# A change to a kernel

A Trainium2 kernel in raw Bass. Each change is traced through the code before it is run; then its result is given, and at the end why.

## The inputs

The reference program's inputs, by name, type and shape:

~~~text
L0_attn_hidden_states: float32 [8, 256, 256]
L0_attn_Wq: float32 [256, 256]
L0_attn_Wk: float32 [64, 256]
L0_attn_Wv: float32 [64, 256]
L0_attn_Wo: float32 [256, 256]
L0_ffn_gate_w: float32 [16, 256]
L0_ffn_expert_bias: float32 [16]
L0_ffn_w1: float32 [16, 256, 176]
L0_ffn_w2: float32 [16, 176, 256]
L0_ffn_w3: float32 [16, 256, 176]
L0_ffn_sw1: float32 [256, 352]
L0_ffn_sw2: float32 [352, 256]
L0_ffn_sw3: float32 [256, 352]
L0_c: float32 [8, 256]
L0_wmod: float32 [256, 1536]
~~~

## The kernel

This version passes the check below. Parts that the changes do not touch are left out, as marked.

~~~python
from contextlib import ExitStack
import math
import numpy as np
import concourse.bass as bass
from concourse import mybir
ALU = mybir.AluOpType
ACT = mybir.ActivationFunctionType
AX = mybir.AxisListType
F32 = mybir.dt.float32
F32R = mybir.dt.float32r
BF16 = mybir.dt.bfloat16
U32 = mybir.dt.uint32
I32 = mybir.dt.int32
P = 128
B, S, HID = 8, 256, 256
QT = S // P
NT = B * QT
KC = HID // P
H, KV, D = 8, 2, 32
REP = H // KV
QKV = (H + 2 * KV) * D
NG = H + 2 * KV
WINDOW = 64
SOFTCAP = 30.0
Q_SCALE = 256.0
THETA = 1000000.0
SCORE_TO_TANH = Q_SCALE / float(np.sqrt(np.float32(D))) / SOFTCAP
MASKED_P = float(np.exp(np.float32(-SOFTCAP)))
LN_EPS, QK_EPS = 1e-5, 1e-6
E, INTER, TOPK, G, TOPK_G = 16, 176, 4, 4, 2
EG = E // G
SHARED = 2
NE = E + SHARED
HA = 112
HB = INTER - HA
HW = INTER + HB
FAR = 1e30
W13, W2A, W2B = KC * 2 * INTER, HID, HID
O2A, O2B = W13, W13 + W2A
O13L, O2AL = W13 + W2A + W2B, 2 * W13 + W2A + W2B
RAW = W13 + W2A + W2B
WE = RAW + W13 + W2A
EARLY = 7
ROW = HID + 2 * E
CAP = P + NT * P
# ... lines 46 to 58 stand in the diff
K1, K0, SC = 128, 192, 320
PC = 384
def constants():
    inv = (1.0 / np.float32(THETA) ** (np.arange(0, D, 2, dtype=np.float32) / np.float32(D))).astype(np.float32)
    freqs = np.arange(S, dtype=np.float32)[:, None] * inv[None, :]
    cos, sin = np.cos(freqs).astype(np.float32), np.sin(freqs).astype(np.float32)
    rope = np.stack([np.concatenate([cos, cos], 1), np.concatenate([-sin, sin], 1)], 1)
    rope = rope.reshape(QT, P, 2, D).transpose(1, 2, 0, 3)
    lower = (np.arange(G)[None, :] < np.arange(G)[:, None]).astype(np.float32)
    key, col = np.arange(P)[:, None], np.arange(SC)[None, :]
    key, query = np.where(col < K1, key + P, key), np.where(col < K1, col + P, col - K1)
    allowed = (key <= query) & (key > query - WINDOW)
    p = np.arange(P)
    wide = lambda x: np.ascontiguousarray(np.broadcast_to(np.asarray(x, np.float32).reshape(1, -1), (P, np.size(x))))
    fill = P * np.arange(E)
    fill[0] = -1
    return {
        "mask": np.where(allowed, 0.0, -1e5).astype(np.float32),
        "rope": np.ascontiguousarray(rope),
        "ident": np.eye(P, dtype=np.float32),
        "before": (p[:, None] < p[None, :]).astype(np.float32),
        "small": np.concatenate([
            wide(lower),
            wide(np.arange(E)),
            wide(CAP * np.arange(E) + P),
            wide(fill),
            (TOPK * (np.arange(NT)[None, :] * P + p[:, None])).astype(np.float32),
            (TOPK * NT * P + np.arange(TILES)[None, :] * P + p[:, None]).astype(np.float32),
            p[:, None].astype(np.float32),
            (p[:, None] - P).astype(np.float32),
            (P * p[:, None]).astype(np.float32),
        ], 1),
    }
SMALL = {}
for _name, _n in (("lower", G * G), ("iota", E), ("base", E), ("fill", E), ("tok", NT), ("spare", TILES), ("row", 1), ("behind", 1), ("rows", 1)):
    SMALL[_name] = slice(sum(x.stop - x.start for x in SMALL.values()), sum(x.stop - x.start for x in SMALL.values()) + _n)
SMALL_N = sum(x.stop - x.start for x in SMALL.values())
GROUPS = [(0, 4), (4, 4), (8, 2), (10, 2), (12, 2), (14, 2)]
LAST = len(GROUPS) - 1
SPLIT_IN = {-1: (0, 1), 0: (2, 3), 1: (4, 5), 2: (6,)}
CHOSEN = {3: 0, 5: 1, 6: 2, 7: 3}
SENT = {4: (0, 1), 5: (2, 3), 6: (4, 5)}
TWO_HT, TWO_Y = 6, 3
ROUTE1 = ("sig biased gmax ggt geq geqm ggt rank gfar*2 maskg masked top*N idx*N idxf onehot picked pick cum*N "
          "wsel wsum*2 cw id2 id3 ids")
ROUTE2 = "place place_k slot_f slots"
TABLES = "edge upto count filled tiles origin upto_end end past origin mine own_row own_e cols*2 tables*3 pad masks"
WORKED = {}
_total = 1
for _m in range(len(GROUPS) + 1):
    for _step in (ROUTE1 + " " + ROUTE2 if _m <= LAST else TABLES).split():
# ... lines 110 to 113 left out
def build(nc, a, out):
    with ExitStack() as whole:
        def sb(name, shape, dt=F32, ctx=whole):
            return ctx.enter_context(nc.sbuf_tensor(name, shape, dt))
        def sem(name):
            return whole.enter_context(nc.semaphore(name))
        mod_rows = nc.dram_tensor("mod_rows", [B, 4, HID], F32, kind="Internal").ap()
        x1d = nc.dram_tensor("x1d", [NT, P, HID], F32, kind="Internal").ap()
        rows_d = nc.dram_tensor("rows_d", [SLOT_ROWS, ROW], F32, kind="Internal").ap()
        y_d = nc.dram_tensor("y_d", [Y_ROWS, HID], F32, kind="Internal").ap()
        hrow = sb("hrow", [P, NT, ROW])
        gate_t = hrow[:, :, HID:HID + E]
        ident = sb("ident", [P, P])
        slots = sb("slots", [P, NT, TOPK], U32)
        raw = sb("raw", [P, 2, RAW])
        shared = sb("w_shared", [P, SHARED, WE], F32R)
# ... lines 130 to 134 left out
        r = named({
            "small": sb("small", [P, SMALL_N]), "bias": sb("bias", [P, E]), "before": sb("before", [P, P], BF16),
            "ones": sb("ones", [P, P], BF16), "cum": sb("cum", [P, NT + 1, E], BF16), "slots": slots,
            "worked": sem("r_worked"), "small_in": sem("r_small_in"), "before_set": sem("r_before_set"), "ones_set": sem("r_ones_set"),
            "counted": sem("r_counted"), "placed": sem("r_placed"), "sent": [sem(f"r_sent{b}") for b in range(B)],
        })
        low = sb("w_low", [P, EARLY - SHARED, WE])
        stage = {n: nc.alloc_sbuf_tensor_at(f"w_stage{n}", [P, RAW], F32, offset=address(nc, low) + 4 * (n - SHARED) * WE)
                 for n in sorted(set(STAGED.values())) if n > 0}
        routed = nc.alloc_sbuf_tensor_at("w_routed", [P, E, WE], F32R, offset=address(nc, low))
        w = named({
            "raw": raw, "shared": shared, "routed": routed, "stage": stage,
            "raw_in": {place: sem(f"w_raw_in{j}") for j, place in enumerate(sorted(set(PLACE_OF.values())))},
            "high": sem("w_high"), "low_p": sem("w_low_p"), "low_d": sem("w_low_d"), "low_b": sem("w_low_b"),
        })
        attention(nc, a, out, mod_rows, x1d, rows_d, y_d, hrow, gate_t, ident, t, w, r)
def address(nc, tensor):
    return nc.lookup_mloc(tensor).addr
def home(w, n):
    return w.shared[:, n] if n < SHARED else w.routed[:, n - SHARED]
def unsplit(w, n):
    place = PLACE_OF[n]
    return w.raw[:, -1 - place] if place < 0 else w.stage[place][:]
def split_done(eng, w, n):
    eng.wait_ge(w.low_d if n in LOW_DVE else w.low_p, LOWS[n])
    eng.wait_ge(w.low_b, n + 1)
def load_raw(eng, a, w, n):
    if BEFORE[n] is not None:
        split_done(eng, w, BEFORE[n])
# ... lines 164 to 177 left out
def after(eng, sem, count):
    if not (isinstance(count, int) and count <= 0):
        eng.wait_ge(sem, count)
def attention(nc, a, out, mod_rows, x1d, rows_d, y_d, hrow, gate_t, ident, tab, w, r):
    with ExitStack() as ctx:
        def sb(name, shape, dt=F32):
            return ctx.enter_context(nc.sbuf_tensor(name, shape, dt))
        def sem(name):
            return ctx.enter_context(nc.semaphore(name))
# ... lines 187 to 221 left out
        assert 2 * REP * PC == KC * 6 * HID
# ... lines 223 to 232 left out
        gated, xhat2, scaled2, h2t = (late[:, j] for j in range(4))
# ... lines 234 to 240 left out
        behind = address(nc, w.routed) + 4 * E * WE
        sb("gap", [P, (behind - address(nc, placed)) // 4 - 2 * QT * E])
# ... lines 243 to 245 left out
        ht = sb("ht", [P, KC, S])
        hth = sb("hth", [P, KC, S], F32R)
        htl = sb("htl", [P, KC, S], F32R)
        rcos = sb("rcos", [P, QT, (H + KV) * D])
        g = scratch(sb, 2 * QT)
        sc_ps = ctx.enter_context(nc.psum_tensor("sc_ps", [P, REP, 512], F32))
# ... lines 252 to 254 left out
        s = named({n: sem(n) for n in (
# ... lines 256 to 260 left out
            "stats2_done mv2_done var2_eps rstd2_done xhat2_done scaled2_done h2_done h2_t h2t_done logits_mm gate_done").split()})
        LOADS = [range(0, 1), range(1, 2), range(2, 4), range(4, 6), range(6, 8)]
        x_in = [sem(f"x_in{j}") for j in range(len(LOADS))]
        mod_in = [sem(f"mod_in{p}") for p in range(2)]
        STATS = {-1: range(2, 5), 0: range(5, 8)}
        f = experts(nc, a, out, mod_rows, x1d, rows_d, y_d, hrow, ident, tab, w, r, g, sc_ps, qkv_ps, tp, pv, sem, s)
# ... lines 267 to 271 left out
        def _(sp):
# ... lines 273 to 279 left out
            def load_mod(b, p):
                if not (isinstance(b, int) and b < 2):
                    sp.wait_ge(s.h2_done, b - 1)
                src = mod_rows[bass.ds(b, 1), 0:3].rearrange("o r h -> o (r h)").to_broadcast([P, 3 * HID])
# ... lines 284 to 299 left out
            sp.dma_start(mod_rows.rearrange("b r h -> b (r h)"), rows.rearrange("b r h -> b (r h)")).then_inc(s.rows_stored, 16)
# ... lines 301 to 303 left out
            def store_x1(b):
                sp.wait_ge(s.x1_done, b + 1)
                sp.dma_start(x1d[b * QT:(b + 1) * QT].rearrange("t p h -> p t h"), x1[:, b * QT:(b + 1) * QT]).then_inc(s.written, 16)
# ... lines 307 to 310 left out
            for b in range(2, B):
                if b + 4 < EARLY + 2:
# ... lines 313 to 324 left out
        def _(pool):
# ... lines 326 to 334 left out
            def rotate_sin(b):
# ... lines 336 to 338 left out
                for t in range(QT):
                    src = qkv[:, b % 2, t, 0:(H + KV) * D].rearrange("p (g d) -> p g d", d=D)
                    dst = rsin[:, t].rearrange("p (g d) -> p g d", d=D)
                    for lo, frm in ((0, half), (half, 0)):
                        tab = rope[:, 1, t, lo:lo + half].unsqueeze(1).to_broadcast([P, H + KV, half])
                        pool.tensor_tensor(dst[:, :, lo:lo + half], src[:, :, frm:frm + half], tab, ALU.mult).then_inc(s.rsin_done, 1)
# ... lines 345 to 349 left out
            def normed_v(b, p):
                after(pool, s.pv_mm, 2 * b - 2)
                pool.wait_ge(s.rn_done, (b + 1) * QT)
                for t in range(QT):
                    pool.tensor_tensor(
                        v[:, p, t, :, 0:D], qkv[:, p, t, (H + KV) * D:].rearrange("p (g d) -> p g d", d=D),
                        rn[:, t * NG + H + KV:(t + 1) * NG].unsqueeze(2).to_broadcast([P, KV, D]), ALU.mult).then_inc(s.v_done, 1)
            def step(b, ahead, lead, here, lag):
# ... lines 358 to 364 left out
                if b in SENT:
                    for t in SENT[b][:-1]:
                        send_rows(pool, r, rows_d, hrow, t)
# ... lines 368 to 380 left out
                if b in SENT:
                    send_rows(pool, r, rows_d, hrow, SENT[b][-1])
# ... lines 383 to 385 left out
            def drain():
                for t in range(6, 10):
                    send_rows(pool, r, rows_d, hrow, t)
                second_rstd(B - 2)
                send_rows(pool, r, rows_d, hrow, 10)
                second_rstd(B - 1)
                for t in range(11, NT):
                    send_rows(pool, r, rows_d, hrow, t)
# ... lines 394 to 397 left out
        def _(act):
# ... lines 399 to 405 left out
            def modulated(b):
# ... lines 407 to 409 left out
                for c in range(KC):
                    scale, shift = (mod_cols[:, 2 * r + c, bass.ds(b, 1)] for r in (1, 0))
                    act.activation(ht[:, c], tp[:, c], ACT.Identity, scale=scale, bias=shift).then_inc(s.ht_done, 1)
                    act.activation(hth[:, c], tp[:, c], ACT.Identity, scale=scale, bias=shift).then_inc(s.hth_done, 1)
# ... lines 414 to 532 left out
        def _(dve):
# ... lines 534 to 537 left out
            dve.tensor_scalar(ct_tanh[:], ct_tanh[:], 0.5, 0.5, ALU.mult, ALU.add).then_inc(s.ct_silu_done, 1)
            dve.wait_ge(s.ct_silu_done, 1)
            dve.tensor_tensor(ct_silu[:], ct_tanh[:], ct[:], ALU.mult).then_inc(s.ct_silu_done, 1)
            def columns():
# ... lines 542 to 544 left out
                dve.tensor_scalar(mod_cols[:, 2:4], cols[:, 2:4], 1.0, None, ALU.add).then_inc(s.cols_done, 1)
            def layernorm1_stats(b):
# ... lines 547 to 555 left out
                dve.tensor_scalar(veps[:, part], mv[:, part, 1], LN_EPS, None, ALU.add).then_inc(s.var_eps, 1)
            def layernorm1_apply(b):
                after(dve, s.xhat_t, b)
                dve.wait_ge(s.rstd_done, b + 1)
                for t in range(QT):
                    dve.tensor_scalar(xhat[:, t], x1[:, bass.ds(b * 2 + t, 1)].rearrange("p o h -> p (o h)"), mv[:, b * QT + t, 0:1], rstd[:, b * QT + t:b * QT + t + 1],
                                      ALU.subtract, ALU.mult).then_inc(s.xhat_done, 1)
            def rotate_cos(b):
                dve.wait_ge(s.qkv_done, b + 1)
                for t in range(QT):
                    tab = rope[:, 0, t].unsqueeze(1).to_broadcast([P, H + KV, D])
                    dve.tensor_tensor(rcos[:, t].rearrange("p (g d) -> p g d", d=D), qkv[:, b % 2, t, 0:(H + KV) * D].rearrange("p (g d) -> p g d", d=D),
                                      tab, ALU.mult).then_inc(s.rcos_done, 1)
            def centre(b):
# ... lines 570 to 572 left out
                dve.tensor_tensor(qkv[:, b % 2, :, 0:(H + KV) * D], rcos[:], rsin[:], ALU.add).then_inc(s.rot_done, 1)
                dve.wait_ge(s.rot_done, b + 1)
                dve.tensor_reduce(sums[:], groups, AX.X, ALU.add).then_inc(s.sums_done, 1)
                dve.wait_ge(s.sums_done, b + 1)
                dve.scalar_tensor_tensor(out=groups, in0=sums[:].unsqueeze(2).to_broadcast([P, QT * NG, D]), scalar=-1.0 / D, in1=groups,
                                         op0=ALU.mult, op1=ALU.add).then_inc(s.centered, 1)
            def mean_square(b):
                dve.wait_ge(s.squared, b + 1)
                dve.tensor_reduce(sumsq[:], squares[:].rearrange("p t (g d) -> p (t g) d", d=D), AX.X, ALU.add).then_inc(s.sumsq_done, 1)
                dve.wait_ge(s.sumsq_done, b + 1)
                dve.tensor_scalar(meansq[:], sumsq[:], 1.0 / D, QK_EPS, ALU.mult, ALU.add).then_inc(s.rn_eps, 1)
            def normed_qk(b):
                after(dve, s.q_t, b)
                after(dve, s.k_t, b)
                for t in range(QT):
                    dve.wait_ge(s.rn_done, b * QT + t + 1)
                    for c in range(KV):
                        dve.tensor_scalar(kn[:, t, c], qkv[:, b % 2, t, (H + c) * D:(H + c + 1) * D].unsqueeze(1).to_broadcast([P, REP, D]),
                                          rn[:, t * NG + H + c:t * NG + H + c + 1], None, ALU.mult).then_inc(s.k_done, 1)
                    dve.tensor_tensor(qn[:, t].rearrange("p (g d) -> p g d", d=D), qkv[:, b % 2, t, 0:H * D].rearrange("p (g d) -> p g d", d=D),
                                      rn[:, t * NG:t * NG + H].unsqueeze(2).to_broadcast([P, H, D]), ALU.mult).then_inc(s.q_done, 1)
            def normalise(b, g):
# ... lines 595 to 602 left out
                dve.tensor_tensor(attn[:, :, g * REP * D:(g + 1) * REP * D].rearrange("p t (h d) -> p t h d", d=D), o[:, :, :, 0:D],
                                  rden[:].unsqueeze(3).to_broadcast([P, QT, REP, D]), ALU.mult).then_inc(s.attn_done, 1)
            def residual(b, p):
                dve.wait_ge(s.wo_mm, b + 1)
                dve.wait_ge(mod_in[p], 8 * (b - p) + 16)
                dve.tensor_tensor(gated, qkv_ps[:, 1].rearrange("p (t h) -> p t h", t=QT), mod[:, p, 0:1].to_broadcast([P, QT, HID]), ALU.mult)\
# ... lines 609 to 611 left out
                dve.tensor_tensor(x1_b, gated, x1_b, ALU.add).then_inc(s.x1_done, 1)
            def layernorm2(b):
# ... lines 614 to 622 left out
                dve.tensor_scalar(veps2[:], mv2[:, :, 1], LN_EPS, None, ALU.add).then_inc(s.var2_eps, 1)
            def normed2(b):
                after(dve, s.scaled2_done, b)
                dve.wait_ge(s.rstd2_done, b + 1)
                for t in range(QT):
                    dve.tensor_scalar(xhat2[:, t], x1[:, bass.ds(b * 2 + t, 1)].rearrange("p o h -> p (o h)"), mv2[:, t, 0:1], rstd2[:, t:t + 1],
                                      ALU.subtract, ALU.mult).then_inc(s.xhat2_done, 1)
            def modulate(b, p):
                dve.wait_ge(s.xhat2_done, (b + 1) * QT)
                dve.tensor_tensor(scaled2, xhat2, mod[:, p, 2:3].to_broadcast([P, QT, HID]), ALU.mult).then_inc(s.scaled2_done, 1)
                dve.wait_ge(s.scaled2_done, b + 1)
                dve.tensor_tensor(hrow[:, b * QT:(b + 1) * QT, 0:HID], scaled2, mod[:, p, 1:2].to_broadcast([P, QT, HID]), ALU.add).then_inc(s.h2_done, 1)
            def split_h(b):
# ... lines 636 to 638 left out
                dve.tensor_tensor(htl[:], ht[:], hth[:].bitcast(F32), ALU.subtract).then_inc(s.htl_done, 1)
            def step(b, ahead, lead, here, lag):
# ... lines 641 to 656 left out
                if b in CHOSEN:
                    dve.wait_ge(s.gate_done, b - 1)
                    choose(dve, r, g, hrow, CHOSEN[b])
# ... lines 660 to 672 left out
                if b == -1:
                    dve.wait_ge(s.rows_copied, 2)
                    dve.tensor_scalar(rows[:, 2], rows[:, 2], 1.0, None, ALU.add).then_inc(s.rows_done, 1)
                    gates = rows[:, 0:4:3]
                    dve.tensor_scalar(rows_neg, gates, -1.0, None, ALU.mult).then_inc(s.rows_gates, 1)
# ... lines 678 to 680 left out
                    dve.tensor_scalar(rows_sign, rows_sign, 2.0, -1.0, ALU.mult, ALU.add).then_inc(s.rows_gates, 1)
                    dve.wait_ge(s.rows_gates, 4)
                    dve.scalar_tensor_tensor(out=gates, in0=rows_neg, scalar=0.25, in1=rows_sign, op0=ALU.max, op1=ALU.mult).then_inc(s.rows_done, 1)
# ... lines 684 to 706 left out
            def drain(unit):
# ... lines 708 to 710 left out
                choose(dve, r, g, hrow, LAST - 2)
# ... lines 712 to 728 left out
                choose_groups(dve, r, g, hrow, LAST - 1)
# ... lines 730 to 732 left out
                choose_experts(dve, r, g, hrow, LAST - 1)
                unit(4)
                choose_weights(dve, r, g, hrow, LAST - 1)
# ... lines 736 to 739 left out
                choose_groups(dve, r, g, hrow, LAST)
                unit(6)
                choose_experts(dve, r, g, hrow, LAST)
                unit(7)
                choose_weights(dve, r, g, hrow, LAST)
# ... lines 745 to 756 left out
        def _(pe):
# ... lines 758 to 764 left out
            def split3(out_ap, xh, xl, wh, wl):
                n = len(xh)
                for k in range(n):
                    pe.matmul(out_ap, xh[k], wh[k], start=(k == 0), stop=False)
                    pe.matmul(out_ap, xh[k], wl[k], start=False, stop=False)
                    mm = pe.matmul(out_ap, xl[k], wh[k], start=False, stop=(k == n - 1))
# ... lines 771 to 784 left out
            def project(b):
# ... lines 786 to 792 left out
                for t in range(QT):
                    mm = split3(qkv_ps[:, t, 0:QKV], [hth[:, c, t * P:(t + 1) * P] for c in range(KC)], [htl[:, c, t * P:(t + 1) * P] for c in range(KC)],
# ... lines 795 to 832 left out
            def weigh(b, p, g):
# ... lines 834 to 847 left out
                pe.matmul(o[:, 0], masked[:], v[:, p, 1, g].unsqueeze(1).to_broadcast([P, REP, D + 1]), start=True, stop=False, skip_group_check=True)
# ... lines 849 to 854 left out
            def step(b, ahead, lead, here, lag):
# ... lines 856 to 899 left out
                if lag:
# ... lines 901 to 905 left out
                    for t in range(QT):
                        for c in range(KC):
                            mm = pe.transpose(tp[:, c, t * P:(t + 1) * P], hrow[:, (b - 1) * QT + t, c * P:(c + 1) * P], ident[:])
# ... lines 909 to 937 left out
            def turn_h2(b):
# ... lines 939 to 941 left out
                for t in range(QT):
                    for c in range(KC):
                        mm = pe.transpose(tp[:, c, t * P:(t + 1) * P], hrow[:, b * QT + t, c * P:(c + 1) * P], ident[:])
# ... lines 945 to 951 left out
            def drain(unit):
# ... lines 953 to 985 left out
                f.spread(pe)
# ... lines 987 to 991 left out
def scratch(alloc, n):
    return named({
        "sig": alloc("sig", [P, n, E], F32), "biased": alloc("biased", [P, n, E], F32), "gmax": alloc("gmax", [P, n, G], F32),
# ... lines 995 to 999 left out
        "place_k": alloc("place_k", [P, n, TOPK, E], F32), "slot_f": alloc("slot_f", [P, n, TOPK], F32),
# ... lines 1001 to 1003 left out
def choose(dve, r, g, hrow, m):
    choose_groups(dve, r, g, hrow, m)
    choose_experts(dve, r, g, hrow, m)
    choose_weights(dve, r, g, hrow, m)
def choose_groups(dve, r, g, hrow, m):
# ... lines 1009 to 1012 left out
    gate_t = hrow[:, here, HID:HID + E]
    n_gate = [P, n, G, G]
    dve.wait_ge(r.small_in, 48)
    dve.tensor_scalar(g.sig[:, 0:n], gate_t, 0.5, 0.5, ALU.mult, ALU.add).then_inc(r.worked, 1)
    dve.wait_ge(r.worked, at("sig"))
    dve.tensor_tensor(g.biased[:, 0:n], g.sig[:, 0:n], r.bias[:].unsqueeze(1).to_broadcast([P, n, E]), ALU.add).then_inc(r.worked, 1)
# ... lines 1019 to 1021 left out
    other, own = g.gmax[:, 0:n].unsqueeze(2).to_broadcast(n_gate), g.gmax[:, 0:n].unsqueeze(3).to_broadcast(n_gate)
# ... lines 1023 to 1026 left out
    dve.tensor_tensor(g.g_eq[:, 0:n], g.g_eq[:, 0:n], lower.unsqueeze(1).to_broadcast(n_gate), ALU.mult).then_inc(r.worked, 1)
    dve.wait_ge(r.worked, at("geqm"))
    dve.tensor_tensor(g.g_gt[:, 0:n], g.g_gt[:, 0:n], g.g_eq[:, 0:n], ALU.add).then_inc(r.worked, 1)
    dve.wait_ge(r.worked, at("ggt", 2))
    dve.tensor_reduce(g.rank[:, 0:n], g.g_gt[:, 0:n], AX.X, ALU.add).then_inc(r.worked, 1)
    dve.wait_ge(r.worked, at("rank"))
    dve.tensor_scalar(g.gfar[:, 0:n], g.rank[:, 0:n], float(TOPK_G), -FAR, ALU.is_ge, ALU.mult).then_inc(r.worked, 1)
    dve.tensor_scalar(g.rank[:, 0:n], g.rank[:, 0:n], float(TOPK_G), None, ALU.is_lt).then_inc(r.worked, 1)
    dve.wait_ge(r.worked, at("gfar", 2))
    spread = lambda x: x[:, 0:n].unsqueeze(3).to_broadcast([P, n, G, EG])
    b4 = g.biased[:, 0:n].rearrange("p t (g k) -> p t g k", g=G)
    dve.tensor_tensor(b4, b4, spread(g.rank), ALU.mult).then_inc(r.worked, 1)
    dve.wait_ge(r.worked, at("maskg"))
    dve.tensor_tensor(b4, b4, spread(g.gfar), ALU.add).then_inc(r.worked, 1)
    dve.wait_ge(r.worked, at("masked"))
def choose_experts(dve, r, g, hrow, m):
# ... lines 1043 to 1054 left out
    dve.tensor_tensor(g.onehot[:, 0:n], c("iota").unsqueeze(1).unsqueeze(1).to_broadcast(n_hot), g.idxf[:, 0:n].unsqueeze(3).to_broadcast(n_hot), ALU.is_equal).then_inc(r.worked, 1)
    dve.wait_ge(r.worked, at("onehot"))
    dve.tensor_reduce(g.picked[:, 0:n], g.onehot[:, 0:n].rearrange("p t k e -> p t e k"), AX.X, ALU.add).then_inc(r.worked, 1)
    dve.wait_ge(r.worked, at("picked"))
    dve.tensor_copy(g.pick[:, 0:n], g.picked[:, 0:n]).then_inc(r.worked, 1)
    for t in range(n):
        dve.tensor_tensor(r.cum[:, t0 + t + 1], r.cum[:, t0 + t], g.picked[:, t], ALU.add).then_inc(r.worked, 1)
        dve.wait_ge(r.worked, at("cum", t + 1))
def choose_weights(dve, r, g, hrow, m):
# ... lines 1064 to 1067 left out
    gate_t = hrow[:, here, HID:HID + E]
    dve.tensor_tensor(g.wsel[:, 0:n], g.picked[:, 0:n], g.sig[:, 0:n], ALU.mult).then_inc(r.worked, 1)
    dve.wait_ge(r.worked, at("wsel"))
    dve.tensor_reduce(g.wsum[:, 0:n], g.wsel[:, 0:n], AX.X, ALU.add).then_inc(r.worked, 1)
# ... lines 1072 to 1074 left out
    dve.tensor_tensor(gate_t, g.wsel[:, 0:n], g.wsum[:, 0:n].unsqueeze(2).to_broadcast([P, n, E]), ALU.mult).then_inc(r.worked, 1)
    dve.scalar_tensor_tensor(out=g.id2[:, 0:n], in0=g.onehot[:, 0:n, 2], scalar=2.0, in1=g.onehot[:, 0:n, 1], op0=ALU.mult, op1=ALU.add).then_inc(r.worked, 1)
    dve.wait_ge(r.worked, at("id2"))
    dve.scalar_tensor_tensor(out=g.id3[:, 0:n], in0=g.onehot[:, 0:n, 3], scalar=3.0, in1=g.id2[:, 0:n], op0=ALU.mult, op1=ALU.add).then_inc(r.worked, 1)
    dve.wait_ge(r.worked, at("id3"))
    dve.tensor_tensor(hrow[:, here, HID + E:ROW].bitcast(I32), g.id3[:, 0:n], c("tok")[:, here].unsqueeze(2).to_broadcast([P, n, E]), ALU.add).then_inc(r.worked, 1)
# ... lines 1081 to 1087 left out
def place_rows(dve, r, g, counted, m):
    t0, n = GROUPS[m]
    at = lambda name: WORKED[name, 1, m]
    dve.tensor_tensor(g.place[:, 0:n], counted[:, 0:n], constant(r, "base").unsqueeze(1).to_broadcast([P, n, E]), ALU.add).then_inc(r.worked, 1)
    dve.wait_ge(r.worked, at("place"))
    dve.tensor_tensor(g.place_k[:, 0:n], g.onehot[:, 0:n], g.place[:, 0:n].unsqueeze(2).to_broadcast([P, n, TOPK, E]), ALU.mult).then_inc(r.worked, 1)
    dve.wait_ge(r.worked, at("place_k"))
    dve.tensor_reduce(g.slot_f[:, 0:n], g.place_k[:, 0:n], AX.X, ALU.add).then_inc(r.worked, 1)
    dve.wait_ge(r.worked, at("slot_f"))
    dve.tensor_copy(r.slots[:, t0:t0 + n], g.slot_f[:, 0:n]).then_inc(r.worked, 1)
def send_rows(pool, r, rows_d, hrow, t):
    m = max(m for m in range(len(GROUPS)) if GROUPS[m][0] <= t)
    pool.wait_ge(r.worked, WORKED["slots", 1, m])
    for k in range(TOPK):
        pool.indirect_dma_start(rows_d, bass.IndirectOffsetOnAxis(ap=r.slots[:, t, k:k + 1], axis=0), hrow[:, t], None).then_inc(r.sent[t // QT], 16)
def experts(nc, a, out, mod_rows, x1d, rows_d, y_d, hrow, ident, tab, w, r, g, sc_ps, qkv_ps, tp, pv, sem, attn):
    XR, YR, XB, HB3 = 6, 3, 3, 2
    taken = [address(nc, w.routed) + 4 * E * WE]
    def sb(name, shape, dt=F32):
        at = taken[0]
        taken[0] += (math.prod(shape[1:]) * 4 + 31) // 32 * 32
        return nc.alloc_sbuf_tensor_at(name, shape, dt, offset=at)
    xh = sb("f_xh", [P, XB, KC, P], F32R)
    xl = sb("f_xl", [P, XB, KC, P], F32R)
    silu = sb("silu", [P, 2, INTER])
    hid = sb("hid", [P, HB3, HW])
    hth = sb("f_hth", [P, 2, 2, P], F32R)
    htl = sb("f_htl", [P, 2, 2, P], F32R)
    tables_at = taken[0]
    yout = sb("yout", [P, YR, HID])
    xin = sb("xin", [P, XR, ROW])
    to = sb("to", [P, TILES], I32)
    taken = [tables_at]
    within = lambda name, shape, dt: sb("l_" + name, shape, dt)
    upto = within("upto", [P, E, E], F32)
    count = within("count", [P, E], F32)
    filled = within("filled", [P, E, E], F32)
    tiles = within("tiles", [P, E], F32)
    origin = within("origin", [P, E], F32)
    upto_end = within("upto_end", [P, E, E], F32)
    end = within("end", [P, E], F32)
    past = within("past", [P, E + 1], F32)
    mine = within("mine", [P, E], F32)
    own_row = within("own_row", [P, E], F32)
    own_e = within("own_e", [P, E], F32)
    cols = within("cols", [P, 2], F32)
    first_row = within("first_row", [P, TILES], F32)
    assert taken[0] <= address(nc, g.sig)
    yt = nc.alloc_sbuf_tensor_at("yt", [P, NT, TOPK * HID], F32, offset=address(nc, w.routed))
    x1t = nc.alloc_sbuf_tensor_at("x1t", [P, NT, HID], F32, offset=address(nc, w.routed) + 4 * NT * TOPK * HID)
    gb = w.raw[:].rearrange("p a n -> p (a n)")[:, 0:B * HID].rearrange("p (b h) -> p b h", b=B)
    up = sc_ps[:, 0:2]
    xt_ps = qkv_ps[:, 0, 0:KC * P].rearrange("p (c q) -> p c q", c=KC)
    turned = [sc_ps[:, 2], tp[:].rearrange("p c q -> p (c q)")]
    results = [sc_ps[:, 3], qkv_ps[:, 1], pv[:]]
    counted = pv[:, 0:QT * E].rearrange("p (t e) -> p t e", e=E)
    totals = pv[:, QT * E:(QT + 1) * E]
    spread_ps = pv[:, P:P + 2 * TILES].rearrange("p (j i) -> p j i", j=2)
    def ht_bank(u):
        return (u - TWO_HT) % 2 if u >= TWO_HT else 0
    def y_bank(j):
        if j >= FIRST + TILES:
            return (j - FIRST - TILES) % 3
        return (j - TWO_Y) % 2 if j >= TWO_Y else 0
# ... lines 1152 to 1162 stand in the diff
    last = [first[j] + (SHARED if jobs[j][0] == "shared" else 1) - 1 for j in range(len(jobs))]
    N = len(units)
    COMBINE_AT = SHARED * FIRST + TILES + 6
    PUT = {}
    for t in range(FIRST, NT):
        PUT.setdefault(last[TILES + t] + 5, []).append(t)
    for t in range(FIRST):
        PUT.setdefault(COMBINE_AT + t, []).append(t)
    ORDER = [t for u in sorted(PUT) for t in PUT[u]]
    def starts(u):
        return 0 <= u < N and units[u][1] == 0
    def ends(u):
        return 0 <= u < N and last[units[u][0]] == u
    def store(sp, n, t):
        sp.wait_ge(s.stored, n + 1)
        sp.dma_start(out[t], x1t[:, t]).then_inc(out_sent, 16)
    def sync(sp):
        for n in range(EARLY + 2, NE):
            if n not in LOAD_AT.values():
                load_raw(sp, a, w, n)
        for b in range(B):
            sp.wait_ge(r.sent[b], 16 * TOPK * QT)
        sp.wait_ge(r.worked, WORKED["masks", 1, LAST + 1])
# ... lines 1186 to 1204 stand in the diff
    def gpsimd(pool):
        for i in range(TILES):
            pool.wait_ge(s.evac, FIRST + i + 1)
            pool.wait_ge(s.to, i + 1)
# ... lines 1209 to 1215 stand in the diff
    def scalar(act):
        def high_x(j):
            act.wait_ge(s.xt, j + 1)
            if j >= XB:
                act.wait_ge(s.up, last[j - XB] + 1)
            act.activation(xh[:, j % XB], xt_ps[:], ACT.Copy).then_inc(s.xh, 1)
        def gate(u):
            act.wait_ge(s.up, u + 1)
            after(act, s.hid, u - 1)
            act.activation(silu[:, u % 2], up[:, u % 2, 0:INTER], ACT.Silu).then_inc(s.silu, 1)
        def high(u):
            act.wait_ge(s.ht, u + 1)
            after(act, s.down, u - 1)
            act.activation(hth[:, u % 2].rearrange("p c q -> p (c q)"), turned[ht_bank(u)][:, 0:2 * P], ACT.Copy).then_inc(s.hth, 1)
        def evacuate(j):
            kind, t = jobs[j]
            act.wait_ge(s.down, last[j] + 1)
            if kind == "shared":
                act.wait_ge(r.sent[t // QT], 16 * TOPK * QT)
                act.activation(hrow[:, t, 0:HID], results[y_bank(j)][:, 0:HID], ACT.Copy).then_inc(s.evac, 1)
            else:
                if t >= YR:
                    act.wait_ge(y_sent[t % YR], 16 * (t // YR))
                act.activation(yout[:, t % YR], results[y_bank(j)][:, 0:HID], ACT.Copy).then_inc(s.evac, 1)
        def split_high(n):
            act.wait_ge(w.raw_in[PLACE_OF[n]], 16 * TURN[n])
            if GUEST[n] is not None:
                split_done(act, w, GUEST[n])
            act.activation(home(w, n)[:, 0:RAW], unsplit(w, n), ACT.Copy).then_inc(w.high, 1)
        def step(u):
            for n in range(EARLY, NE):
                if u == HIGH_AT[n]:
                    split_high(n)
            if u in LOAD_AT:
                load_raw(act, a, w, LOAD_AT[u])
            if starts(u + 2):
                high_x(units[u + 2][0])
            if ends(u - 4) and units[u - 4][0] < FIRST + TILES:
                evacuate(units[u - 4][0])
            if 0 <= u < N:
                gate(u)
# ... lines 1257 to 1279 stand in the diff
                combine(dve, t)
    def place_last(dve):
        dve.wait_ge(r.counted, LAST + 1)
        place_rows(dve, r, g, counted, LAST)
    at = lambda name, n=1: WORKED[name, n, LAST + 1]
    c = lambda name: constant(r, name)
    def count_tiles(dve):
        dve.memset(past[:, 0:1], 1.0).then_inc(r.worked, 1)
        n_e = [P, E, E]
        dve.tensor_tensor(upto[:], c("iota").unsqueeze(1).to_broadcast(n_e), c("iota").unsqueeze(2).to_broadcast(n_e), ALU.is_le).then_inc(r.worked, 1)
        dve.tensor_copy(count[:], totals).then_inc(r.worked, 1)
        dve.wait_ge(r.worked, at("count"))
        dve.tensor_tensor(filled[:], count[:].unsqueeze(2).to_broadcast(n_e), c("fill").unsqueeze(1).to_broadcast(n_e), ALU.is_gt).then_inc(r.worked, 1)
        dve.wait_ge(r.worked, at("filled"))
        dve.tensor_reduce(tiles[:], filled[:], AX.X, ALU.add).then_inc(r.worked, 1)
        dve.tensor_tensor(origin[:], count[:], c("base"), ALU.add).then_inc(r.worked, 1)
        dve.wait_ge(r.worked, at("tiles"))
        dve.tensor_tensor(upto_end[:], tiles[:].unsqueeze(1).to_broadcast(n_e), upto[:], ALU.mult).then_inc(r.worked, 1)
        dve.wait_ge(r.worked, at("upto_end"))
        dve.tensor_reduce(end[:], upto_end[:], AX.X, ALU.add).then_inc(r.worked, 1)
        dve.wait_ge(r.worked, at("end"))
        dve.tensor_scalar(past[:, 1:E + 1], end[:], c("row"), None, ALU.is_le).then_inc(r.worked, 1)
        dve.scalar_tensor_tensor(out=origin[:], in0=end[:], scalar=-float(P), in1=origin[:], op0=ALU.mult, op1=ALU.add).then_inc(r.worked, 1)
        dve.wait_ge(r.worked, at("past"))
        dve.tensor_tensor(mine[:], past[:, 0:E], past[:, 1:E + 1], ALU.subtract).then_inc(r.worked, 1)
        dve.wait_ge(r.worked, at("mine"))
        dve.scalar_tensor_tensor(out=own_row[:], in0=origin[:], scalar=c("rows"), in1=mine[:], op0=ALU.add, op1=ALU.mult).then_inc(r.worked, 1)
        dve.tensor_tensor(own_e[:], mine[:], c("iota"), ALU.mult).then_inc(r.worked, 1)
        dve.wait_ge(r.worked, at("own_e"))
        dve.tensor_reduce(cols[:, 0:1], own_row[:], AX.X, ALU.add).then_inc(r.worked, 1)
        dve.tensor_reduce(cols[:, 1:2], own_e[:], AX.X, ALU.add).then_inc(r.worked, 1)
    def tables(dve):
        dve.wait_ge(s.spread, 1)
        dve.tensor_copy(tab.row[:], spread_ps[0:1, 0]).then_inc(r.worked, 1)
        dve.tensor_copy(tab.expert[:], spread_ps[0:1, 1]).then_inc(r.worked, 1)
        dve.tensor_copy(first_row[:], spread_ps[:, 0]).then_inc(r.worked, 1)
        dve.wait_ge(r.worked, at("tables", 3))
        dve.scalar_tensor_tensor(out=first_row[:], in0=spread_ps[:, 1], scalar=float(CAP), in1=first_row[:], op0=ALU.mult, op1=ALU.subtract).then_inc(r.worked, 1)
        dve.wait_ge(r.worked, at("pad"))
        dve.scalar_tensor_tensor(out=tab.spare[:], in0=first_row[:], scalar=c("behind"), in1=c("spare"), op0=ALU.is_gt, op1=ALU.mult).then_inc(r.worked, 1)
    def vector(dve):
        def low_x(j):
            dve.wait_ge(s.xh, j + 1)
            dve.tensor_tensor(xl[:, j % XB], xt_ps[:], xh[:, j % XB].bitcast(F32), ALU.subtract).then_inc(s.xl, 1)
        def target(i):
            e = nc.values_load(tab.expert[0:1, i:i + 1], engines=[mybir.EngineType.DVE], min_val=0, max_val=E - 1,
                               skip_runtime_bounds_check_because="held to E - 1 when worked out")
            ids = xin[:, i % XR, bass.ds(e + (HID + E), 1)].bitcast(I32)
            dve.tensor_tensor(to[:, i:i + 1], ids, tab.spare[:, i:i + 1], ALU.bitwise_or).then_inc(s.to, 1)
            return xin[:, i % XR, bass.ds(e + HID, 1)]
        def hidden(u):
            j, _ = units[u]
            kind, i = jobs[j]
            if kind == "routed":
                dve.wait_ge(x_in[i % XR], 16 * (i // XR) + 16)
                weight = target(i)
            dve.wait_ge(s.silu, u + 1)
            after(dve, s.ht, u - 1)
            for to_cols, cols, done in ((slice(INTER, HW), slice(HA, INTER), s.dup), (slice(0, INTER), slice(0, INTER), s.hid)):
                y = up[:, u % 2, INTER + cols.start:INTER + cols.stop]
                if kind == "routed":
                    dve.scalar_tensor_tensor(out=hid[:, u % HB3, to_cols], in0=silu[:, u % 2, cols], scalar=weight, in1=y,
                                             op0=ALU.mult, op1=ALU.mult).then_inc(done, 1)
                else:
                    dve.tensor_tensor(hid[:, u % HB3, to_cols], silu[:, u % 2, cols], y, ALU.mult).then_inc(done, 1)
        def low(u):
            dve.wait_ge(s.hth, u + 1)
            dve.tensor_tensor(htl[:, u % 2].rearrange("p c q -> p (c q)"), turned[ht_bank(u)][:, 0:2 * P],
                              hth[:, u % 2].rearrange("p c q -> p (c q)").bitcast(F32), ALU.subtract).then_inc(s.htl, 1)
        def step(u):
            if starts(u + 2):
                low_x(units[u + 2][0])
            for n in range(EARLY, NE):
                if u == HIGH_AT[n] + 1:
                    if n in LOW_DVE:
                        split_low(dve, w, n)
                    split_low_b(dve, w, n)
            if 0 <= u < N:
# ... lines 1358 to 1363 stand in the diff
    def tensor(pe):
        held = {}
        def load_expert(u):
            kind, i = jobs[units[u][0]]
            if kind == "routed":
                held[u] = nc.values_load(tab.expert[0:1, i:i + 1], engines=[mybir.EngineType.PE], min_val=0, max_val=E - 1,
                                         skip_runtime_bounds_check_because="held to E - 1 when worked out")
        def weights(u):
            j, e = units[u]
            kind, i = jobs[j]
            if kind == "shared":
                return lambda rows, lo, hi: w.shared[0:rows, e, lo:hi]
            return lambda rows, lo, hi: w.routed[0:rows, bass.ds(held[u], 1), lo:hi].rearrange("p o n -> p (o n)")
        def turn_x(j):
            kind, i = jobs[j]
            if kind == "shared":
                src = hrow[:, i]
            else:
                pe.wait_ge(x_in[i % XR], 16 * (i // XR) + 16)
                src = xin[:, i % XR]
            after(pe, s.xl, j)
            for c in range(KC):
                mm = pe.transpose(xt_ps[:, c], src[:, c * P:(c + 1) * P], ident[:])
            mm.then_inc(s.xt, 1)
        def up_mm(u):
            j, _ = units[u]
            at = weights(u)
            pe.wait_ge(s.xl, j + 1)
            after(pe, s.hid, u - 1)
            if jobs[j][0] == "routed":
                n = min(jobs[j][1], E - 1) + SHARED + 1
                if n > EARLY:
                    split_done(pe, w, n - 1)
                    split_done(pe, w, n - 2)
            o = up[:, u % 2, 0:2 * INTER]
            for c in range(KC):
                wh, wl = at(P, c * 2 * INTER, (c + 1) * 2 * INTER), at(P, O13L + c * 2 * INTER, O13L + (c + 1) * 2 * INTER)
                pe.matmul(o, xh[:, j % XB, c], wh, start=(c == 0), stop=False)
                pe.matmul(o, xl[:, j % XB, c], wh, start=False, stop=False)
                mm = pe.matmul(o, xh[:, j % XB, c], wl, start=False, stop=(c == KC - 1))
            mm.then_inc(s.up, 1)
        def turn(u):
            pe.wait_ge(s.dup, u + 1)
            pe.wait_ge(s.hid, u + 1)
            after(pe, s.htl, same_before(ht_bank, u))
            to = turned[ht_bank(u)]
            pe.transpose(to[:, 0:P], hid[:, u % HB3, 0:P], ident[:])
            pe.transpose(to[:, P:2 * P], hid[:, u % HB3, HA:HW], ident[:]).then_inc(s.ht, 1)
        def down_mm(u):
# ... lines 1413 to 1415 left out
            pe.wait_ge(s.htl, u + 1)
            begin, end = first[j] == u, last[j] == u
            if begin:
                before = same_before(y_bank, j)
                after(pe, s.evac, min(before, FIRST + TILES))
                after(pe, s.taken, before - FIRST - TILES)
            o = results[y_bank(j)][:, 0:HID]
            pe.matmul(o, hth[0:HA, q, 0], at(HA, O2A, O2B), start=begin, stop=False)
            pe.matmul(o, htl[0:HA, q, 0], at(HA, O2A, O2B), start=False, stop=False)
            pe.matmul(o, hth[0:HA, q, 0], at(HA, O2AL, WE), start=False, stop=False)
            pe.matmul(o, hth[:, q, 1], at(P, O2B, RAW), start=False, stop=False)
            pe.matmul(o, htl[:, q, 1], at(P, O2B, RAW), start=False, stop=end and j < FIRST + TILES).then_inc(s.down, 1)
        def add_rows(t):
            pe.wait_ge(yt_in[t], 32)
            o = results[y_bank(TILES + t)][:, 0:HID]
            for k in range(TOPK):
                mm = pe.matmul(o, ident[:], yt[:, t, k * HID:(k + 1) * HID], start=False, stop=(k == TOPK - 1))
            mm.then_inc(s.total, 1)
        def step(u):
# ... lines 1435 to 1444 left out
            if ends(u - 5) and units[u - 5][0] >= FIRST + TILES:
# ... lines 1446 to 1451 left out
    def spread(pe):
        pe.wait_ge(r.worked, WORKED["cols", 2, LAST + 1])
        for j in range(2):
            mm = pe.matmul(spread_ps[:, j], cols[0:TILES, j:j + 1].to_broadcast([TILES, P]), ident[0:TILES, 0:TILES], start=True, stop=True)
        mm.then_inc(s.spread, 1)
    return named({"units": N, "sync": sync, "gpsimd": gpsimd, "scalar": scalar, "vector": vector, "tensor": tensor, "place_last": place_last,
                  "count_tiles": count_tiles, "tables": tables, "finish": finish, "count_last": count_last, "spread": spread})
def lay_out(i):
    f = {k: np.asarray(x) for k, x in i.items()}
    chunks = lambda w: np.ascontiguousarray(w.reshape(KC, P, -1).transpose(1, 0, 2))
    sh1 = f["L0_ffn_sw1"].reshape(HID, SHARED, INTER).transpose(1, 0, 2)
    sh3 = f["L0_ffn_sw3"].reshape(HID, SHARED, INTER).transpose(1, 0, 2)
    w1 = np.concatenate([sh1, f["L0_ffn_w1"]])
    w3 = np.concatenate([sh3, f["L0_ffn_w3"]])
    w2 = np.concatenate([f["L0_ffn_sw2"].reshape(SHARED, INTER, HID), f["L0_ffn_w2"]])
    w13 = np.concatenate([w1, w3], 2).reshape(NE, KC, P, 2 * INTER).transpose(0, 2, 1, 3).reshape(NE, P, W13)
    w2a = np.concatenate([w2[:, 0:HA], np.zeros((NE, P - HA, HID), np.float32)], 1)
# ... lines 1469 to 1481 left out
def kernel(**inputs):
# ... lines 1483 to 1486 left out
    for name, x in lay_out(inputs).items():
# ... lines 1488 to 1494 left out
~~~

## The check

Each version is built for the chip and then run in the instruction-level simulator with its race detector on. The run must end, and the outputs must be finite and agree with the reference within bounds. A version can fail by a data race, a semaphore race, a deadlock, NaN or inf, wrong values, a read of memory that it has not written, or a refusal by the build. The simulator fills memory that was never written with NaN and refuses most reads of bytes that still belong to an earlier tile.

## Change 1, to the kernel above

~~~diff
--- before.py
+++ after.py
@@ -46,13 +46,13 @@
 TILES = TOPK * NT + E
 SLOT_ROWS = E * CAP
 Y_ROWS = TOPK * NT * P + TILES * P
-FIRST = 8
+FIRST = 10
 STAGED = {9: 17, 10: 16, 11: 15, 12: 14, 15: 17, 16: -2, 17: -1}
 PLACE_OF = {n: STAGED.get(n, -1 - n % 2) for n in range(NE)}
 BEFORE = {n: max([m for m in range(n) if PLACE_OF[m] == PLACE_OF[n]], default=None) for n in range(NE)}
 GUEST = {n: max([m for m in range(n) if PLACE_OF[m] == n], default=None) for n in range(NE)}
 TURN = {n: 1 + sum(PLACE_OF[m] == PLACE_OF[n] for m in range(n)) for n in range(NE)}
-HIGH_AT = {n: 8 + 2 * (n - EARLY) for n in range(EARLY, NE)}
+HIGH_AT = {n: 10 + 2 * (n - EARLY) for n in range(EARLY, NE)}
 LOW_DVE = tuple(range(EARLY, NE))
 LOAD_AT = {HIGH_AT[BEFORE[n]] + 3: n for n in range(EARLY, NE) if BEFORE[n] in HIGH_AT}
 LOWS = {n: sum((m in LOW_DVE) == (n in LOW_DVE) for m in range(n + 1)) for n in range(NE)}
@@ -1152,11 +1152,16 @@
     def same_before(bank, n):
         return next((m + 1 for m in range(n - 1, -1, -1) if bank(m) == bank(n)), 0)
     s = named({n: sem("f_" + n) for n in (
-        "xt xh xl up silu hid dup ht hth htl down evac to total taken summed stored added1 added2 gated spread").split()})
+        "xt xh xl up silu hid dup ht hth htl down evac to total taken based stored added1 added2 spread").split()})
     x_in = [sem(f"f_x_in{j}") for j in range(XR)]
     y_sent = [sem(f"f_y_sent{j}") for j in range(YR)]
     yt_in = [sem(f"f_yt_in{t}") for t in range(NT)]
     gb_in, out_sent = sem("f_gb_in"), sem("f_out_sent")
+    x1_in = sem("f_x1_in")
+    x1b = w.raw[:].rearrange("p a n -> p (a n)")[:, B * HID:(B + 1) * HID]
+    GATES_AT = 20
+    LOAD_X1_AT = {GATES_AT + 4 + 4 * t: t for t in range(FIRST)}
+    BASE_AT = {SHARED * FIRST + i - 2: t for i, t in LOAD_X1_AT.items()}
     jobs = [("shared", t) for t in range(FIRST)] + [("routed", i) for i in range(TILES)] + [("shared", t) for t in range(FIRST, NT)]
     units = [(j, e) for j, (kind, _) in enumerate(jobs) for e in range(SHARED if kind == "shared" else 1)]
     first = [units.index((j, 0)) for j in range(len(jobs))]
@@ -1186,19 +1191,25 @@
         for i in range(TILES):
             if i >= XR:
                 sp.wait_ge(s.hid, first[FIRST + i - XR] + 1)
+            if i == GATES_AT:
+                for n in (NE - 2, NE - 1):
+                    split_done(sp, w, n)
+                for b in range(B):
+                    sp.dma_start(gb[:, b], mod_rows[b:b + 1, 3].to_broadcast([P, HID])).then_inc(gb_in, 16)
+            if i in LOAD_X1_AT:
+                t = LOAD_X1_AT[i]
+                after(sp, s.based, 2 * t)
+                sp.dma_start(x1b, x1d[t]).then_inc(x1_in, 16)
             row = nc.values_load(tab.row[0:1, i:i + 1], engines=[mybir.EngineType.SP], min_val=0, max_val=SLOT_ROWS - P,
                                  skip_runtime_bounds_check_because="sums of tiles stay inside the rows")
             sp.dma_start(xin[:, i % XR], rows_d[bass.ds(row, P)]).then_inc(x_in[i % XR], 16)
-        for n in (NE - 2, NE - 1):
-            split_done(sp, w, n)
-        for b in range(B):
-            sp.dma_start(gb[:, b], mod_rows[b:b + 1, 3].to_broadcast([P, HID])).then_inc(gb_in, 16)
         for j in range(YR):
             sp.wait_ge(y_sent[j], 16 * len(range(j, TILES, YR)))
         for t in ORDER:
             rows = y_d[t * P * TOPK:(t + 1) * P * TOPK].rearrange("(p k) h -> p (k h)", k=TOPK)
             sp.dma_start(yt[:, t], rows).then_inc(yt_in[t], 16)
-            sp.dma_start(x1t[:, t], x1d[t]).then_inc(yt_in[t], 16)
+            if t >= FIRST:
+                sp.dma_start(x1t[:, t], x1d[t]).then_inc(yt_in[t], 16)
         for n, t in enumerate(ORDER):
             store(sp, n, t)
         sp.wait_ge(out_sent, 16 * NT)
@@ -1209,7 +1220,7 @@
             pool.indirect_dma_start(y_d, bass.IndirectOffsetOnAxis(ap=to[:, i:i + 1], axis=0), yout[:, i % YR], None)\
                 .then_inc(y_sent[i % YR], 16)
         for t in range(FIRST):
-            pool.wait_ge(yt_in[t], 32)
+            pool.wait_ge(yt_in[t], 16)
             pool.tensor_tensor(yt[:, t, 0:2 * HID], yt[:, t, 0:2 * HID], yt[:, t, 2 * HID:4 * HID], ALU.add).then_inc(s.added1, 1)
             pool.wait_ge(s.added1, t + 1)
             pool.tensor_tensor(yt[:, t, 0:HID], yt[:, t, 0:HID], yt[:, t, HID:2 * HID], ALU.add).then_inc(s.added2, 1)
@@ -1257,23 +1268,25 @@
             if 0 <= u - 2 < N:
                 high(u - 2)
         return step
+    def base(dve, t):
+        dve.wait_ge(s.evac, t + 1)
+        dve.wait_ge(gb_in, 16 * B)
+        dve.tensor_tensor(hrow[:, t, 0:HID], hrow[:, t, 0:HID], gb[:, t // QT], ALU.mult).then_inc(s.based, 1)
+        dve.wait_ge(s.based, 2 * t + 1)
+        dve.wait_ge(x1_in, 16 * (t + 1))
+        dve.tensor_tensor(hrow[:, t, 0:HID], hrow[:, t, 0:HID], x1b, ALU.add).then_inc(s.based, 1)
     def combine(dve, t):
-        n = ORDER.index(t)
         if t < FIRST:
             dve.wait_ge(s.added2, t + 1)
-            total = yt[:, t, 0:HID]
-            dve.wait_ge(s.evac, t + 1)
-            dve.tensor_tensor(total, total, hrow[:, t, 0:HID], ALU.add).then_inc(s.summed, 1)
-            dve.wait_ge(s.summed, t + 1)
-            dve.wait_ge(gb_in, 16 * B)
-            dve.tensor_tensor(yt[:, t, HID:2 * HID], total, gb[:, t // QT], ALU.mult).then_inc(s.gated, 1)
-            dve.wait_ge(s.gated, t + 1)
+            dve.tensor_tensor(yt[:, t, HID:2 * HID], yt[:, t, 0:HID], gb[:, t // QT], ALU.mult).then_inc(s.based, 1)
+            dve.wait_ge(s.based, 2 * FIRST + t + 1)
+            dve.tensor_tensor(x1t[:, t], yt[:, t, HID:2 * HID], hrow[:, t, 0:HID], ALU.add).then_inc(s.stored, 1)
         else:
             dve.wait_ge(s.total, t - FIRST + 1)
             dve.wait_ge(gb_in, 16 * B)
             dve.tensor_tensor(yt[:, t, HID:2 * HID], results[y_bank(TILES + t)][:, 0:HID], gb[:, t // QT], ALU.mult).then_inc(s.taken, 1)
             dve.wait_ge(s.taken, t - FIRST + 1)
-        dve.tensor_tensor(x1t[:, t], yt[:, t, HID:2 * HID], x1t[:, t], ALU.add).then_inc(s.stored, 1)
+            dve.tensor_tensor(x1t[:, t], yt[:, t, HID:2 * HID], x1t[:, t], ALU.add).then_inc(s.stored, 1)
     def finish(dve):
         for u in range(N + 4, max(PUT) + 1):
             for t in PUT.get(u, []):
@@ -1358,6 +1371,8 @@
                 hidden(u)
             if 0 <= u - 2 < N:
                 low(u - 2)
+            if u in BASE_AT:
+                base(dve, BASE_AT[u])
             for t in PUT.get(u, []):
                 combine(dve, t)
         return step
~~~

### Trace

1. Diff in order.
 - `FIRST` 8→10 and `HIGH_AT` base 8→10: job list, units, `y_bank`, weight splits.
 - Names: `summed` and `gated` leave, `based` and `x1_in` enter. `x1b` is a slice of `raw`. `LOAD_X1_AT` and `BASE_AT` are step maps.
 - `sync`: the `gb` loads move to tile 20, `x1b` loads are added inside the tile loop, and x1t loads are kept only for t >= 10.
 - `gpsimd`: `yt_in[t]` is awaited at 16.
 - `base` is new, `combine` is rewritten, and the vector `step` calls `base`.

2. Geometry. TILES = 64+16 = 80. Units: 20 shared, 80 routed, 12 shared, so N = 112 as before. Routed tile i is unit 20+i. `COMBINE_AT` = 106, so t = 0..9 combine at 106..115. For t = 10..15, `last[80+t]+5` gives 106, 108, ..., 116. `finish` covers `range(116, 117)`, so t = 15 is reached. `PUT[106]` is [10, 0], and ORDER flattens the same lists, so the n-th `stored` increment matches the n-th store.

3. Do weights arrive in time? `HIGH_AT[17]` = 30, with its low part at DVE step 31. Tile i holds an expert no greater than i, because `fill[0] = -1` gives each expert a tile. Expert 15 (n = 17) first matters at unit 35. Expert 5 (n = 7) matters at unit 25 and is split at 10. `LOAD_AT` becomes {13:13, 15:14, 17:15, 25:16, 27:17}. The load of 17 waits for the split of 14, at ACT step 24 and DVE step 25, and precedes `split_high(17)` at 30. Guests: 14 waits for 12 (20 < 24), and 17 waits for 15 (26 < 30). Every relative distance is kept, and PE also has `split_done`.

4. Shared jobs 8 and 9. `evacuate` overwrites `hrow[:, t, 0:HID]` after `r.sent[4] >= 128`. Rows 8 and 9 belong to group 2, chosen at b = 6, and are sent by the pool drain in `range(6, 10)`. ACT meets these evacuations at steps 21 and 23. The printed send path has no dependence on them.

5. PSUM banks. Job 89 has `y_bank` (89-3)%2 = 0. Jobs 90, 91, 92 take 0, 1, 2. For 90, `before` = 90 and evac >= 90 covers job 89. For 91, before = 89. For 92 there is none earlier, and `pv` last held counts and the spread, consumed before routed work. For 93, before = 91: evac >= 90 and taken >= 1. `add_rows(10)` uses `y_bank(90)`, and `combine(10)` uses the same. This closes.

6. Is `raw` free at tile 20? Place -1 is `raw[:,0]`, and -2 is `raw[:,1]`. Their last users are weights 17 and 16. SP waits `split_done` for 16 and 17 before writing. `gb` takes floats 0..2047 and `x1b` 2048..2303 of 2432, so they are disjoint and in bounds. Could SP hang there? At i = 20 it first needs hid >= `first[24]+1` = 35, and DVE reaches unit 34 after step 31, so the split wait depends on nothing later.

7. The `x1b` handshake. Loads occur at i = 24+4t, bases at step 42+4t.
 - t = 0: SP at i = 24 waits hid 39, loads, x1_in 16. DVE at step 42 waits evac 1, gb_in 128, writes, waits based 1, x1_in 16, then based reaches 2.
 - t = 1: SP at i = 28 waits hid 43 and based 2. The second is produced at the end of step 42, just after `hidden(42)`.
 - t = 5: i = 44, hid 59, based 10, from base(4) at step 58.
 - t = 9: i = 60, based 18, from base(8) at step 74; base(9) is at 78.
 Only one `x1b` DMA is in flight, since based 2t implies that DVE observed x1_in 16t. The shared semaphore is therefore not the early-count hazard that the Trainium skill's DMA page describes for two transfers in flight.

8. Can SP waiting on `based` starve DVE? SP holds tile 24+4t until base(t-1) at step 38+4t. Tiles through 23+4t, units through 43+4t, are already issued, so the units around step 38+4t have inputs. base(t-1) needs load t-1, issued at i = 20+4t. There is no cycle.

9. Is `hrow` safe for DVE to rewrite? Its ACT write is covered by `s.evac >= t+1`, and ACT had waited for `r.sent`. The PE transpose reads precede that job's down matmul. The two in-place operations are separated by `s.based >= 2t+1`. The read in `combine` follows `s.based >= 21+t`; only DVE increments this semaphore, so reaching that value requires both base increments for every t. The Trainium skill's vector page asks for such a wait on a same-engine read after write, and it is present.

10. `combine` for t < 10. `added2` covers both pool adds, including the read of columns HID:2HID, so the multiply may overwrite them. The `gb_in` wait is gone here, yet DVE already took it in `base`. `x1t[:, t]` lies in routed weight space. The write follows `added2`, hence `yt_in[t]`, hence the yt load issued after all `y_sent`, hence every routed evacuation and down matmul. PE reads of those weights are finished.

11. `yt_in` counts: t < 10 gets one DMA and the pool wait is 16. For t >= 10 two DMAs arrive and `add_rows` waits 32, so both are full. `store` waits `stored` in ORDER, and each branch increments once.

12. Is `x1d` written before SP reads it at tile 24? Stores increment `s.written`; its wait stands in lines left out. The old x1d read had no printed wait in `sync` either, so any ordering comes from attention's unseen lines or through engines. The new read still follows all `r.sent`, `masks` and the split of weight 17. Nothing printed shows a missing order, though this cannot be closed completely.

13. Arithmetic: (shared + routed)·gate + x1 becomes (shared·gate + x1) + routed·gate, with `gb[:, t // QT]` for t = 0..9 selecting batches 0..4. Only rounding differs. Operands are F32 in SBUF starting at partition 0, and both DVE inputs share a quadrant. The semaphore total is unchanged: two removed, two added.

14. Weighing: no printed fault survives. The riskiest new access is the reused `x1b`, closed by `after(sp, s.based, 2 * t)` and the `x1_in` wait. The remaining doubt is the earlier `x1d` and `mod_rows` read against unseen waits. A pass is forecast.

Verdict before the run: it passes the check (chance of passing: 86 in 100).

### Result

The version passed the check.

## Why change 1 passed

A near version failed with a data race:

~~~text
RaceCondition: Single-core race (core 0)
READ(xin_61) without proper synchronization with prior op WRITE(x1b_78) that updates f_x1_in0 to 16, but this READ only waited on f_x1_in0 >= 0. The prior op is SDMA packets on HWDGE queue of SP (qSPDynamicHW) engines 0,1,2,3,4,5,6,7,8,9,10,11,12,13,14,15 (#93 on engine 0).
Prior Instruction I-408 :  SP DMACopy wait:S[f_hid]>=39 out=[dt.float32@x1b_78_set:[[1024, 128], [256, 2], [1, 256]]] in=[dt.float32@x1d_set:[[256, 128], [32768, 2], [1, 256]]] queue=qSPDynamicHW mode=Copy oob_is_err=True cce_op=AluOpType.bypass single_packet=False ant_dge_precooked=True  update:S[f_x1_in0]+=16
[cut]
~~~

From that version to this one (the hunks that bear on the fault; one other is left out):

~~~diff
--- before.py
+++ after.py
@@ -1158,11 +1158,9 @@
     yt_in = [sem(f"f_yt_in{t}") for t in range(NT)]
     gb_in, out_sent = sem("f_gb_in"), sem("f_out_sent")
-    assert FIRST % QT == 0
-    x1_in = [sem(f"f_x1_in{j}") for j in range(2)]
-    assert 2 * QT * HID * 4 <= address(nc, g.slot_f) - address(nc, g.sig)
-    x1b = nc.alloc_sbuf_tensor_at("x1b", [P, 2, QT, HID], F32, offset=address(nc, g.sig))
+    x1_in = sem("f_x1_in")
+    x1b = w.raw[:].rearrange("p a n -> p (a n)")[:, B * HID:(B + 1) * HID]
     GATES_AT = 20
-    LOAD_X1_AT = {GATES_AT + 4 + 4 * b: b for b in range(FIRST // QT)}
-    BASE_AT = {SHARED * FIRST + GATES_AT + 4 + 2 * t: t for t in range(FIRST)}
+    LOAD_X1_AT = {GATES_AT + 4 + 4 * t: t for t in range(FIRST)}
+    BASE_AT = {SHARED * FIRST + i - 2: t for i, t in LOAD_X1_AT.items()}
     jobs = [("shared", t) for t in range(FIRST)] + [("routed", i) for i in range(TILES)] + [("shared", t) for t in range(FIRST, NT)]
     units = [(j, e) for j, (kind, _) in enumerate(jobs) for e in range(SHARED if kind == "shared" else 1)]
@@ -1200,7 +1198,7 @@
                     sp.dma_start(gb[:, b], mod_rows[b:b + 1, 3].to_broadcast([P, HID])).then_inc(gb_in, 16)
             if i in LOAD_X1_AT:
-                b = LOAD_X1_AT[i]
-                after(sp, s.based, 2 * QT * (b - 1))
-                sp.dma_start(x1b[:, b % 2], x1d[b * QT:(b + 1) * QT].rearrange("t p h -> p t h")).then_inc(x1_in[b % 2], 16)
+                t = LOAD_X1_AT[i]
+                after(sp, s.based, 2 * t)
+                sp.dma_start(x1b, x1d[t]).then_inc(x1_in, 16)
             row = nc.values_load(tab.row[0:1, i:i + 1], engines=[mybir.EngineType.SP], min_val=0, max_val=SLOT_ROWS - P,
                                  skip_runtime_bounds_check_because="sums of tiles stay inside the rows")
~~~

The riskiest access is the new buffer `x1b`, because a DMA fills it while routed tiles still stream through `xin`. It now lies in `raw`: `gb` takes floats 0 to 2047, `x1b` takes 2048 to 2303, and `raw` holds 2432. Before the first write SP runs `split_done` for weights 16 and 17, the last users of both halves. Each reload is held by `after(sp, s.based, 2 * t)`, and each read by `dve.wait_ge(x1_in, 16 * (t + 1))`.

The near version placed `x1b` at `address(nc, g.sig)`. The printed `assert taken[0] <= address(nc, g.sig)` covers only the tables, 3968 bytes from `tables_at`; `yout` and `xin` over the same start reach 9984 bytes. The other assert only keeps `x1b` short of `g.slot_f`. The message names the result: `READ(xin_61)` against `WRITE(x1b_78)` by I-408, which waits `f_hid` >= 39, the load at i = 24. The `xin` reader had waited on no `f_x1_in0`. The address of `g.sig` is not printed, but the named pair shows the overlap; which instruction read `xin` is cut off.

The deciding rule comes from the code and the message: two names over the same bytes need an order between their accesses where at least one of the two is a write.

The trace in hindsight. The forecast was right. Step 6 decided it, with the disjoint ranges in `raw` and the wait for weights 16 and 17; step 7 closed reuse.

Step 3 says "Every relative distance is kept". Loads keep their distance to the splits, but routed units begin 4 later (16 to 20) while `HIGH_AT` moves by 2. Weight 7 was split 13 steps before unit 21 and is now split 15 before unit 25, so the margin grows by 2.

Step 12 rested on left-out lines for `x1d`, and step 14 kept that doubt with `mod_rows`. The pass settles both for the simulator only; on a chip they are not run.

To carry over. When a change lays a new DMA target over existing memory, list in bytes every name that covers it and is live then, including aliases that an existing assert does not bound, and find the wait on the last user before the first write.
